# Value projection computed transposed and turned back on the PE, with a new side-unit schedule and split counting

A Trainium2 kernel in raw Bass, reviewed for correctness before it was run.

## The reference

~~~python
import numpy as np
import jax
import jax.numpy as jnp
def _softmax(x, axis=-1):
    return jax.nn.softmax(x, axis=axis)
def _gelu(x):
    return jax.nn.gelu(x, approximate=True)
def _silu(x):
    return jax.nn.silu(x)
def _sigmoid(x):
    return jax.nn.sigmoid(x)
def _layernorm(x, axis=-1, eps=1e-05):
    m = jnp.mean(x, axis=axis, keepdims=True)
    v = jnp.var(x, axis=axis, keepdims=True)
    return (x - m) / jnp.sqrt(v + eps)
def _scatter_add(tgt, idx, src, axis=0):
    return tgt.at[idx].add(src)
def _segment_sum(src, seg, n):
    return jax.ops.segment_sum(src, seg, n)
kernel_name = 'mk_adj_preln_d1_adj_r2_b0ef6a'
def setup_inputs(seed: int=0):
    np.random.seed(seed)
    _w = jnp.asarray
    def _rec_inputs():
        import jax
        import jax.numpy as jnp
        _gk = jax.random.key(seed)
        x = 7.22e-05 + 1 * jax.random.normal(jax.random.fold_in(_gk, 1), (8, 1024, 512), jnp.float32)
        _a = jax.random.bernoulli(jax.random.fold_in(_gk, 2), 0.0078125, (8, 1024, 1024))
        _a = jnp.logical_or(_a, jnp.swapaxes(_a, -1, -2))
        _a = jnp.logical_or(_a, jnp.eye(1024, dtype=bool))
        _af = _a.astype(jnp.float32)
        _af = _af * jax.random.uniform(jax.random.fold_in(_gk, 3), (8, 1024, 1024), jnp.float32, 0.05, 4.42607)
        adj = _af
        return (x, adj)
    x, adj = _rec_inputs()
    def _L0_gnn_setup():
        import jax, jax.numpy as jnp
        import numpy as np
        NUM_HEADS = 16
        key = jax.random.key(seed)
        ks = jax.random.split(key, 7)
        B, N, D = (16, 256, 512)
        return {'x': jax.random.normal(ks[0], (B, N, D), dtype=jnp.float32), 'spatial_encoding': jax.random.normal(ks[1], (B, N, N), dtype=jnp.float32), 'edge_encoding': jax.random.normal(ks[2], (B, N, N), dtype=jnp.float32), 'Wq': jax.random.normal(ks[3], (D, D), dtype=jnp.float32) * D ** (-0.5), 'Wk': jax.random.normal(ks[4], (D, D), dtype=jnp.float32) * D ** (-0.5), 'Wv': jax.random.normal(ks[5], (D, D), dtype=jnp.float32) * D ** (-0.5), 'Wo': jax.random.normal(ks[6], (D, D), dtype=jnp.float32) * D ** (-0.5)}
    _L0_gnn_all = _L0_gnn_setup()
    _L0_gnn_in = {k: v for k, v in _L0_gnn_all.items() if k in ('Wq', 'Wk', 'Wv', 'Wo')}
    del _L0_gnn_all
    return {'x': x, 'adj': adj, 'L0_gnn_Wq': _L0_gnn_in['Wq'], 'L0_gnn_Wk': _L0_gnn_in['Wk'], 'L0_gnn_Wv': _L0_gnn_in['Wv'], 'L0_gnn_Wo': _L0_gnn_in['Wo']}
def reference(x, adj, L0_gnn_Wq, L0_gnn_Wk, L0_gnn_Wv, L0_gnn_Wo):
    import jax
    import jax.numpy as jnp
    def _L0_gnn_ref(x, spatial_encoding, edge_encoding, Wq, Wk, Wv, Wo):
        import jax, jax.numpy as jnp
        import numpy as np
        NUM_HEADS = 16
        B, N, D = x.shape
        H = NUM_HEADS
        hd = D // H
        scale = D ** (-0.5)
        def split_heads(t):
            return t.reshape(B, N, H, hd).transpose(0, 2, 1, 3)
        q = split_heads(x @ Wq.T)
        k = split_heads(x @ Wk.T)
        v = split_heads(x @ Wv.T)
        bias = (spatial_encoding + edge_encoding)[:, None]
        a = jnp.einsum('bhnd,bhmd->bhnm', q, k) * scale + bias
        row_nonzero = jnp.any(a != 0, axis=-1, keepdims=True)
        a = jnp.where(row_nonzero, a, -jnp.inf)
        p = jax.nn.softmax(a, axis=-1)
        p = jnp.where(jnp.isnan(p), 0.0, p)
        o = jnp.einsum('bhnm,bhmd->bhnd', p, v)
        o = o.transpose(0, 2, 1, 3).reshape(B, N, D)
        return o @ Wo.T
    h = jnp.maximum(_layernorm(x, axis=-1), 0.0)
    x = x + _L0_gnn_ref(h, adj, adj, L0_gnn_Wq, L0_gnn_Wk, L0_gnn_Wv, L0_gnn_Wo)
    return x
_drawn_inputs = setup_inputs
def setup_inputs(seed=0):
    import zlib
    import numpy as np
    out = dict(_drawn_inputs(seed))
    spreads = {}
    factors = {'L0_gnn_Wq': 3.005, 'L0_gnn_Wk': 2.957}
    for name, (base, spread) in spreads.items():
        noise = np.random.default_rng([zlib.crc32(name.encode()), seed]).standard_normal(out[name].shape)
        drawn = base * np.exp(spread * noise) if base else spread * noise
        out[name] = jnp.asarray(drawn.astype(out[name].dtype))
    for name, factor in factors.items():
        out[name] = (out[name] * factor).astype(out[name].dtype)
    return out
~~~

## The kernel before

This version passed the check below.

~~~python
from contextlib import ExitStack
import concourse.bass as bass
from concourse import mybir
F32 = mybir.dt.float32
F32R = mybir.dt.float32r
ALU = mybir.AluOpType
ACT = mybir.ActivationFunctionType
P = 128
B, N, D = 8, 1024, 512
H = 16
HD = D // H
J = P // HD
G = H // J
T = N // P
KC = D // P
SLOTS = T * 8
BSLOTS = G * SLOTS
STEPS = G * T * J
EPS = 1e-5
SCALE = D ** -0.5
BIG = 3.0e38
T_LAG = 10
PV_LAG = 12
DVE_BLOCKS = (0, 3, 6)
TAIL = PV_LAG + 5
def plan():
    parts = []
    for g in range(G):
        where = {("q", 1): (0, 1, 2, 3), ("rT", 1): (13,), ("rB", 1): (16,), ("rT", 0): (45,), ("rB", 0): (48,)}
        if g == 0:
            where.update({("k", 0): (5, 6, 7, 8), ("v", 0): (9, 10, 11, 12), ("k", 1): (49, 50, 51, 52),
                          ("v", 1): (53, 54, 55, 56), ("q", 0): (57, 58, 59, 60)})
            for t in range(T):
                where["o", t] = tuple(17 + int(0.84 * (4 * t + p)) for p in range(4))
        elif g == G - 1:
            where.update({("k", 0): (22, 23, 24, 25), ("v", 0): (27, 28, 29, 30), ("k", 1): (34, 35, 36, 37),
                          ("v", 1): (39, 40, 41, 42), ("q", 0): (49, 50, 51, 52)})
            for t in range(T):
                where["hT", t] = ((5, 6, 7, 8, 17, 18, 19, 20)[t],)
        else:
            where.update({("k", 0): (18, 19, 21, 22), ("v", 0): (24, 26, 28, 30), ("k", 1): (32, 34, 35, 36),
                          ("v", 1): (38, 40, 42, 44), ("q", 0): (50, 51, 53, 54)})
        for unit, slots in sorted(where.items(), key=lambda kv: kv[1][0]):
            for p, s in enumerate(slots):
                parts.append((g * SLOTS + s, g, unit, p, p == len(slots) - 1))
    return parts
PLAN = plan()
def exists(g, unit, first, last):
    if first and g == 0 and (unit[0] == "o" or unit in (("rT", 1), ("rB", 1))):
        return False
    return not (last and g == G - 1 and (unit == ("q", 0) or unit[0] in ("hT", "k", "v")))
def ranks(first, last):
    order = [(g, u) for _, g, u, p, _ in PLAN if p == 0 and exists(g, u, first, last)]
    return {x: n for n, x in enumerate(order)}
RANK = {(f, la): ranks(f, la) for f in (False, True) for la in (False, True)}
UNITS = len(RANK[False, False])
FIRST_UNITS = len(RANK[True, False])
HEAD = [("hT", t) for t in range(T)] + [("k", 0), ("v", 0), ("k", 1), ("v", 1), ("q", 0)]
HEAD_UNITS = len(HEAD)
W_ORDER = "kvq"
LACK = UNITS - FIRST_UNITS
def fed(b, g, unit):
    if unit == ("q", 1):
        return b, g
    return (b, g + 1) if g + 1 < G else (b + 1, 0)
def adj_gnn(nc, x, adj, wq, wk, wv, wo, ident_in, pick_in, out):
    with ExitStack() as ctx:
        def sb(name, shape, dt=F32):
            return ctx.enter_context(nc.sbuf_tensor(name, shape, dt))
        def psum(name, shape):
            return ctx.enter_context(nc.psum_tensor(name, shape, F32))
        def sem(name):
            return ctx.enter_context(nc.semaphore(name))
        ident = sb("ident", [P, P])
        pick = sb("pick", [32, 4, P], F32R)
        half = sb("half", [P, 1])
        w_part = sb("w_part", [P, 2, 2, KC, P], F32R)
        wo_sb = sb("wo_sb", [P, KC, D])
        xbuf = sb("xbuf", [P, 4, D])
        stats = sb("stats", [P, 6])
        moments = sb("moments", [P, 4, 2])
        rstd = sb("rstd", [P, 4])
        var_eps = sb("var_eps", [P, 4])
        hT_hi = sb("hT_hi", [P, KC, N], F32R)
        hT_lo = sb("hT_lo", [P, KC, N], F32R)
        part_hi = sb("part_hi", [P, D], F32R)
        part_lo = sb("part_lo", [P, D], F32R)
        k_stack = sb("k_stack", [P, 2, J, N], F32R)
        q_stack = sb("q_stack", [P, J, N], F32R)
        v_sb = sb("v_sb", [P, 2, T, P])
        adj_sb = sb("adj_sb", [P, T, N])
        probs = sb("probs", [P, 2, J, N])
        probsT = sb("probsT", [P, 4, J * P])
        neg_max = sb("neg_max", [P, 2, T * J])
        row_sum = sb("row_sum", [P, 2, T * J])
        keep = sb("keep", [P, 16])
        rinv_parts = sb("rinv_parts", [P, 32], F32R)
        rT = sb("rT", [32, P], F32R)
        oT = sb("oT", [P, G, N])
        scores = psum("scores", [P, 2, N])
        blockT = psum("blockT", [P, 2, J * P])
        o_acc = psum("o_acc", [P, D])
        side = psum("side", [P, D])
        w_split = {n: nc.dram_tensor(f"w{n}_split", (2, KC, P, D), F32, kind="Internal").ap() for n in "qkv"}
        w_whole = {"k": probs[:, 0, 0:2, :], "v": probs[:, 0, 2:4, :], "q": probs[:, 1, 0:2, :]}
        w_whole = {n: w.rearrange("p a (c o) -> p (a c) o", o=D) for n, w in w_whole.items()}
        w_hi = {"k": k_stack[:, 0, 0:2, :], "v": k_stack[:, 1, 0:2, :], "q": q_stack[:, 0:2, :]}
        w_lo = {"k": k_stack[:, 0, 2:4, :], "v": k_stack[:, 1, 2:4, :], "q": q_stack[:, 2:4, :]}
        w_hi = {n: w.rearrange("p a (c o) -> p (a c) o", o=D) for n, w in w_hi.items()}
        w_lo = {n: w.rearrange("p a (c o) -> p (a c) o", o=D) for n, w in w_lo.items()}
        pick_whole = probs[0:32, 1, 2, 0:4 * P].rearrange("p (t o) -> p t o", o=P)
        const_loaded = sem("const_loaded")
        pick_loaded = sem("pick_loaded")
        pick_set = sem("pick_set")
        w_arrived = {n: sem(f"w{n}_arrived") for n in "qkv"}
        w_hi_set = sem("w_hi_set")
        w_lo_set = sem("w_lo_set")
        w_kept = {n: sem(f"w{n}_kept") for n in "qkv"}
        half_set = sem("half_set")
        passed = sem("passed")
        wo_loaded = sem("wo_loaded")
        w_loaded = [sem(f"w_loaded{i}") for i in range(2)]
        adj_loaded = [sem(f"adj_loaded{t}") for t in range(T)]
        x_loaded = [sem(f"x_loaded{i}") for i in range(4)]
        stats_done = sem("stats_done")
        moments_done = sem("moments_done")
        eps_added = sem("eps_added")
        rstd_done = sem("rstd_done")
        normed = sem("normed")
        side_computed = sem("side_computed")
        hi_split = sem("hi_split")
        side_retired = sem("side_retired")
        k_stacked = [sem(f"k_stacked{c}") for c in range(2)]
        q_stacked = [sem(f"q_stacked{c}") for c in range(2)]
        qk_done = sem("qk_done")
        max_done = sem("max_done")
        exp_done = sem("exp_done")
        block_done = sem("block_done")
        act_brought = sem("act_brought")
        dve_brought = sem("dve_brought")
        pv_done = sem("pv_done")
        o_brought = sem("o_brought")
        r_step = sem("r_step")
        r_ready = sem("r_ready")
        y_stored = [sem(f"y_stored{i}") for i in range(4)]
        block = ctx.enter_context(nc.Block())
        def wait(eng, s, value):
            if not isinstance(value, int) or value > 0:
                eng.wait_ge(s, value)
        def wait_apart(eng, s, value):
            wait(eng, s, value)
            if not isinstance(value, int):
                eng.sem_inc(passed, 1)
        def unit_index(b, first, last, g, unit):
            r = RANK[first, last][g, unit]
            if first:
                return HEAD_UNITS + r
            return b * UNITS + (HEAD_UNITS - LACK) + r
        def w_use(b, g, n):
            return b * G * 3 + g * 3 + W_ORDER.index(n), (g * 3 + W_ORDER.index(n)) % 2
        def w_count(b, g, n):
            return (b * G * 3 // 2 + (g * 3 + W_ORDER.index(n)) // 2 + 1) * 32 if isinstance(b, int) else (
                b * (G * 3 // 2) + (g * 3 + W_ORDER.index(n)) // 2 + 1) * 32
        def end_index(n):
            return (B - 1) * UNITS + (HEAD_UNITS - LACK) + len(RANK[False, True]) + n
        def brought(eng, i_tile, mi):
            if mi in DVE_BLOCKS:
                wait(eng, dve_brought, i_tile * len(DVE_BLOCKS) + DVE_BLOCKS.index(mi) + 1)
            else:
                acts = [m for m in range(8) if m not in DVE_BLOCKS]
                wait(eng, act_brought, i_tile * len(acts) + acts.index(mi) + 1)
        def bodies(eng, body, tail):
            body(0, True, False)
            with eng.Fori(1, B - 1) as b:
                body(b, False, False)
            body(B - 1, False, True)
            tail()
        def units_ending(kap, first, last):
            return [(g, u) for s, g, u, _, end in PLAN if s == kap and end and exists(g, u, first, last)]
        @block.sync
        def _(sp):
            def load_x(b, t, after_norm):
                if after_norm:
                    if t >= 4:
                        wait_apart(sp, y_stored[t % 4], (b * 2 + 1) * 16)
                sp.dma_start(xbuf[:, t % 4, :], x[b, t * P:(t + 1) * P, :]).then_inc(x_loaded[t % 4], 16)
            def load_w(b, g, n):
                slot = w_use(b, g, n)[1]
                for part in range(2):
                    sp.dma_start(w_part[:, slot, part, :, :].bitcast(F32),
                                 w_split[n][part].rearrange("c p o -> p c o")[:, :, g * P:(g + 1) * P]
                                 ).then_inc(w_loaded[slot], 16)
            def stack_k(buf, c, index):
                wait_apart(sp, side_retired, index + 1)
                for j in range(J):
                    for quad, part in enumerate((part_hi, part_lo, part_hi, part_lo)):
                        sp.dma_start(k_stack[quad * HD:(quad + 1) * HD, buf, j, c * D:(c + 1) * D].bitcast(F32),
                                     part[j * HD:(j + 1) * HD, :].bitcast(F32)).then_inc(k_stacked[c], 16)
            def stack_q(c, index, used):
                wait_apart(sp, side_retired, index + 1)
                wait_apart(sp, qk_done, used)
                for j in range(J):
                    for quad, part in enumerate((part_hi, part_hi, part_lo, part_lo)):
                        sp.dma_start(q_stack[quad * HD:(quad + 1) * HD, j, c * D:(c + 1) * D].bitcast(F32),
                                     part[j * HD:(j + 1) * HD, :].bitcast(F32)).then_inc(q_stacked[c], 16)
            def store_y(b, t, index):
                wait_apart(sp, side_retired, index + 1)
                sp.dma_start(out[b, t * P:(t + 1) * P, :], xbuf[:, t % 4, :]).then_inc(y_stored[t % 4], 16)
            sp.dma_start(ident[:, :], ident_in).then_inc(const_loaded, 16)
            for t in range(4):
                load_x(0, t, False)
            for n in W_ORDER:
                w = {"q": wq, "k": wk, "v": wv}[n]
                sp.dma_start(w_whole[n], w.rearrange("(c p) o -> p c o", p=P)).then_inc(w_arrived[n], 16)
            sp.dma_start(pick_whole, pick_in).then_inc(pick_loaded, 16)
            for i, n in enumerate(W_ORDER):
                wait(sp, w_hi_set, i + 1)
                sp.dma_start(w_split[n][0].rearrange("c p o -> p c o"), w_hi[n].bitcast(F32)).then_inc(w_kept[n], 16)
                wait(sp, w_lo_set, i + 1)
                sp.dma_start(w_split[n][1].rearrange("c p o -> p c o"), w_lo[n].bitcast(F32)).then_inc(w_kept[n], 16)
            for t in range(T):
                if t >= 4:
                    wait(sp, side_computed, t - 3)
                    load_x(0, t, False)
            for n in "kv":
                wait(sp, w_kept[n], 32)
                load_w(0, 0, n)
            for t in range(T):
                sp.dma_start(adj_sb[:, t, :], adj[0, t * P:(t + 1) * P, :]).then_inc(adj_loaded[t], 16)
            wait(sp, w_kept["q"], 32)
            stack_k(0, 0, HEAD.index(("k", 0)))
            wait(sp, side_computed, HEAD.index(("k", 1)) + 1)
            load_w(0, 0, "q")
            stack_k(0, 1, HEAD.index(("k", 1)))
            wait(sp, side_computed, HEAD.index(("v", 1)) + 1)
            load_w(0, 1, "k")
            stack_q(0, HEAD.index(("q", 0)), 0)
            sp.dma_start(wo_sb[:, :, :], wo.rearrange("(c p) o -> p c o", p=P)).then_inc(wo_loaded, 16)
            def body(b, first, last):
                for kap in range(BSLOTS):
                    g, lam = kap // SLOTS, kap % SLOTS
                    for gu, u in units_ending(kap - 1, first, last):
                        index = unit_index(b, first, last, gu, u)
                        bf, gf = fed(b, gu, u)
                        if u[0] == "k":
                            stack_k((gu + 1) % 2, u[1], index)
                        if u[0] == "q":
                            stack_q(u[1], index, b * STEPS + gu * T * J + (T * J // 2 if u[1] == 0 else 0))
                        if u in (("k", 1), ("q", 1), ("v", 1)):
                            nb, ng, nn = bf, gf, {"k": "q", "v": "k", "q": "v"}[u[0]]
                            if u[0] != "k":
                                nb, ng = (bf, gf + 1) if gf + 1 < G else (bf + 1, 0)
                            if not (last and (ng == 0)):
                                wait_apart(sp, side_computed, index + 1)
                                load_w(nb, ng, nn)
                        if u[0] == "o":
                            store_y(b - 1, u[1], index)
                            if u[1] < 4:
                                load_x(b - 1, u[1] + 4, True)
                        if u[0] == "hT" and u[1] < 4:
                            wait_apart(sp, side_computed, index + 1)
                            load_x(b + 1, u[1] + 4, False)
                    if g == G - 1 and not last and lam % 8 == 7:
                        t = lam // 8
                        wait_apart(sp, max_done, b * STEPS + (g * T + t) * J + J)
                        sp.dma_start(adj_sb[:, t, :], adj[b + 1, t * P:(t + 1) * P, :]).then_inc(adj_loaded[t], 16)
                    if g == 1 and lam in (10, 12, 14, 16) and not last:
                        t = (lam - 10) // 2
                        if not first:
                            wait_apart(sp, y_stored[t], b * 2 * 16)
                        load_x(b + 1, t, False)
                    if g == G - 1 and lam in (52, 54, 56, 58):
                        t = (lam - 52) // 2
                        if last:
                            wait_apart(sp, y_stored[t], b * 2 * 16)
                        else:
                            wait_apart(sp, side_computed, unit_index(b, first, last, g, ("hT", t + 4)) + 1)
                        load_x(b, t, True)
            def tail():
                for t in range(T):
                    store_y(B - 1, t, end_index(2 + t))
                    if t < 4:
                        load_x(B - 1, t + 4, True)
                for i in range(4):
                    wait_apart(sp, y_stored[i], B * 2 * 16)
            bodies(sp, body, tail)
        @block.tensor
        def _(pe):
            def side_part(b, g, unit, p, end, index):
                kind, c = unit
                if p == 0:
                    wait(pe, side_retired, index)
                if kind == "hT":
                    wait(pe, normed, b * T + c + 1)
                    for i in range(KC):
                        last = nc.tensor.transpose(side[:, i * P:(i + 1) * P],
                                                   xbuf[:, c % 4, i * P:(i + 1) * P], ident[:, :])
                elif kind in ("k", "q"):
                    if p == 0 and not (kind, c) == ("q", 1):
                        wait(pe, w_loaded[w_use(b, g, kind)[1]], w_count(b, g, kind))
                    slot = w_use(b, g, kind)[1]
                    for n, (w, h) in enumerate(((0, hT_hi), (0, hT_lo), (1, hT_hi))):
                        last = nc.tensor.matmul(side[:, :], w_part[:, slot, w, p, :], h[:, p, c * D:(c + 1) * D],
                                                start=p == 0 and n == 0, stop=p == KC - 1 and n == 2)
                elif kind == "v":
                    slot = w_use(b, g, kind)[1]
                    if p == 0:
                        wait(pe, w_loaded[slot], w_count(b, g, kind))
                    rows = slice((c * 4 + p) * P, (c * 4 + p + 1) * P)
                    for i in range(KC):
                        for n, (h, w) in enumerate(((hT_hi, 0), (hT_hi, 1), (hT_lo, 0))):
                            last = nc.tensor.matmul(side[:, p * P:(p + 1) * P], h[:, i, rows], w_part[:, slot, w, i, :],
                                                    start=i == 0 and n == 0, stop=i == KC - 1 and n == 2)
                elif kind == "rT":
                    wait(pe, r_ready, b * G * 2 + g * 2 + c + 1)
                    last = nc.tensor.transpose(side[0:32, 0:P], rinv_parts[:, :].bitcast(F32), ident[:, :])
                elif kind == "rB":
                    for i in range(4):
                        last = nc.tensor.matmul(side[:, i * P:(i + 1) * P], pick[:, i, :], rT[:, :],
                                                start=True, stop=True)
                elif kind == "o":
                    last = nc.tensor.matmul(side[:, :], oT[:, p, c * P:(c + 1) * P], wo_sb[:, p, :],
                                            start=p == 0, stop=p == KC - 1)
                if end:
                    last.then_inc(side_computed, 1)
            def transposes(tile, t, mi):
                if mi == 0:
                    wait(pe, exp_done, tile * J + J)
                if mi >= 2:
                    brought(pe, tile, mi - 2)
                else:
                    brought(pe, tile - 1, mi + 6)
                for j in range(J):
                    last = nc.tensor.transpose(blockT[:, mi % 2, j * P:(j + 1) * P],
                                               probs[:, t % 2, j, mi * P:(mi + 1) * P], ident[:, :])
                last.then_inc(block_done, 1)
            def products(tile, half_index, gi, t, mi):
                brought(pe, tile, mi)
                if mi == 0 and t % 4 == 0:
                    wait(pe, o_brought, half_index)
                for j in range(J):
                    last = nc.tensor.matmul(o_acc[j * HD:(j + 1) * HD, (t % 4) * P:(t % 4 + 1) * P],
                                            v_sb[:, gi % 2, mi, j * HD:(j + 1) * HD],
                                            probsT[:, mi % 4, j * P:(j + 1) * P],
                                            start=mi == 0, stop=mi == 7, tile_position=(0, j * HD))
                last.then_inc(pv_done, 1)
            wait(pe, const_loaded, 16)
            for n, unit in enumerate(HEAD):
                for p in range(1 if unit[0] == "hT" else 4):
                    side_part(0, 0, unit, p, unit[0] == "hT" or p == 3, n)
            def body(b, first, last):
                for kap in range(BSLOTS + (TAIL if last else 0)):
                    g, t, mi = kap // SLOTS, kap % SLOTS // 8, kap % 8
                    if kap < BSLOTS and mi % 2 == 0:
                        j = mi // 2
                        s = kap // 2
                        if t % 4 == 0 and j == 0:
                            wait(pe, q_stacked[t // 4], (b * G + g + 1) * 16 * J * 4)
                        if t == 0 and j == 0:
                            for c in range(2):
                                wait(pe, k_stacked[c], (b * G + g + 1) * 16 * J * 4)
                        wait(pe, exp_done, b * STEPS + s - 1)
                        for c in range(2):
                            mm = nc.tensor.matmul(scores[:, s % 2, c * D:(c + 1) * D],
                                                  q_stack[:, j, t * P:(t + 1) * P],
                                                  k_stack[:, g % 2, j, c * D:(c + 1) * D], start=True, stop=True)
                        mm.then_inc(qk_done, 1)
                    i = kap - T_LAG
                    if not (first and i < 0) and i < BSLOTS:
                        transposes(b * G * T + i // 8, i // 8 % T, i % 8)
                    for s, gu, u, p, end in PLAN:
                        if s != kap or not exists(gu, u, first, last):
                            continue
                        if u[0] == "hT":
                            bb, gg = b + 1, 0
                        elif u[0] in ("k", "q", "v"):
                            bb, gg = fed(b, gu, u)
                        elif u in (("rT", 1), ("rB", 1)):
                            bb, gg = b, gu - 1
                        else:
                            bb, gg = b, gu
                        side_part(bb, gg, u, p, end, unit_index(b, first, last, gu, u))
                    if kap % 2 == PV_LAG % 2:
                        continue
                    for i in (kap - PV_LAG - 1, kap - PV_LAG):
                        if not (first and i < 0) and i < BSLOTS:
                            products(b * G * T + i // 8, b * G * 2 + i // 32, i // SLOTS % G, i // 8 % T, i % 8)
            def tail():
                for n, unit in enumerate([("rT", 1), ("rB", 1)] + [("o", t) for t in range(T)]):
                    for p in range(4 if unit[0] == "o" else 1):
                        side_part(B - 1, G - 1, unit, p, unit[0] != "o" or p == 3, end_index(n))
            wait(pe, wo_loaded, 16)
            wait(pe, pick_set, 1)
            bodies(pe, body, tail)
        @block.scalar
        def _(act):
            def retire(b, g, unit, index):
                kind, c = unit
                if kind == "hT":
                    act.wait_ge(side_computed, index + 1)
                    nc.scalar.activation(hT_hi[:, :, c * P:(c + 1) * P],
                                         side[:, :].rearrange("p (i n) -> p i n", i=KC), ACT.Relu
                                         ).then_inc(hi_split, 1)
                elif kind == "v":
                    act.wait_ge(side_computed, index + 1)
                    nc.scalar.activation(v_sb[:, g % 2, c * 4:(c + 1) * 4, :],
                                         side[:, :].rearrange("p (i n) -> p i n", i=4), ACT.Copy
                                         ).then_inc(side_retired, 1)
                elif kind == "k":
                    act.wait_ge(side_computed, index + 1)
                    if c == 0:
                        wait(act, q_stacked[1], (b * G + g) * 16 * J * 4)
                    else:
                        wait(act, k_stacked[0], (b * G + g + 1) * 16 * J * 4)
                    nc.scalar.activation(part_hi[:, :], side[:, :], ACT.Copy).then_inc(hi_split, 1)
                elif kind == "q":
                    act.wait_ge(side_computed, index + 1)
                    wait(act, k_stacked[1] if c == 0 else q_stacked[0], (b * G + g + 1) * 16 * J * 4)
                    nc.scalar.activation(part_hi[:, :], side[:, :], ACT.Copy, scale=SCALE / 2).then_inc(hi_split, 1)
            def bring(tile, mi):
                act.wait_ge(block_done, tile * 8 + mi + 1)
                wait(act, pv_done, tile * 8 + mi - 3)
                nc.scalar.activation(probsT[:, mi % 4, :], blockT[:, mi % 2, :], ACT.Copy).then_inc(act_brought, 1)
            def bring_o(half_index, pv_count, o_used):
                act.wait_ge(pv_done, pv_count)
                wait(act, side_computed, o_used)
                nc.scalar.activation(oT[:, half_index // 2 % G, half_index % 2 * D:(half_index % 2 + 1) * D],
                                     o_acc[:, :], ACT.Copy).then_inc(o_brought, 1)
            for n in W_ORDER:
                wait(act, w_arrived[n], 16)
                nc.scalar.activation(w_hi[n], w_whole[n], ACT.Copy).then_inc(w_hi_set, 1)
            for n, unit in enumerate(HEAD):
                retire(0, 0, unit, n)
            def body(b, first, last):
                for kap in range(BSLOTS + (TAIL if last else 0)):
                    g, t, mi = kap // SLOTS, kap % SLOTS // 8, kap % 8
                    i = kap - T_LAG
                    if i % 8 not in DVE_BLOCKS and not (first and i < 0) and i < BSLOTS:
                        bring(b * G * T + i // 8, i % 8)
                    if kap < BSLOTS and mi % 2 == 1:
                        j, s = mi // 2, kap // 2
                        act.wait_ge(max_done, b * STEPS + s + 1)
                        if j == 0:
                            wait(act, block_done, (b * G * T + g * T + t - 1) * 8)
                        nc.scalar.activation(probs[:, t % 2, j, :], scores[:, s % 2, :], ACT.Exp,
                                             bias=neg_max[:, g % 2, t * J + j:t * J + j + 1], scale=-1.0,
                                             accum_out=row_sum[:, g % 2, t * J + j:t * J + j + 1]
                                             ).then_inc(exp_done, 1)
                    i = kap - PV_LAG
                    if i % 32 == 31 and not (first and i < 0) and i < BSLOTS:
                        hh = i // 32
                        o_used = 0
                        if hh == 0 and not first:
                            o_used = unit_index(b, first, last, 0, ("o", T - 1)) + 1
                        bring_o(hh, (b * BSLOTS) + i + 1, o_used)
                    for gu, u in units_ending(kap, first, last):
                        bb, gg = fed(b, gu, u) if u[0] in ("k", "q", "v") else (b, gu)
                        retire(bb, gg, u, unit_index(b, first, last, gu, u))
            bodies(act, body, lambda: None)
        @block.vector
        def _(dve):
            def norm_stats(b, t):
                slot = t % 4
                wait_apart(dve, moments_done, b * T + t)
                dve.wait_ge(x_loaded[slot], norm_loads(b, t))
                nc.vector.bn_stats(stats[:, :], xbuf[:, slot, :]).then_inc(stats_done, 1)
                wait_apart(dve, stats_done, b * T + t + 1)
                nc.vector.bn_aggr(moments[:, slot, :], stats[:, :]).then_inc(moments_done, 1)
            def norm_loads(b, t):
                before = 0 if isinstance(b, int) and b == 0 else 4 * b - 2
                return (before + t // 4 + 1) * 16
            def normalise(b, t):
                slot = t % 4
                dve.wait_ge(rstd_done, b * T + t + 1)
                nc.vector.tensor_scalar(xbuf[:, slot, :], xbuf[:, slot, :], moments[:, slot, 0:1],
                                        rstd[:, slot:slot + 1], ALU.subtract, ALU.mult).then_inc(normed, 1)
            def retire(b, g, unit, index):
                kind, c = unit
                if kind in ("k", "q"):
                    dve.wait_ge(hi_split, split_count(b, g, kind, c))
                    nc.vector.scalar_tensor_tensor(part_lo[:, :], side[:, :], 1.0 if kind == "k" else SCALE / 2,
                                                   part_hi[:, :].bitcast(F32), ALU.mult, ALU.subtract
                                                   ).then_inc(side_retired, 1)
                elif kind == "hT":
                    dve.wait_ge(hi_split, split_count(b, g, kind, c))
                    nc.vector.scalar_tensor_tensor(hT_lo[:, :, c * P:(c + 1) * P],
                                                   side[:, :].rearrange("p (i n) -> p i n", i=KC), 0.0,
                                                   hT_hi[:, :, c * P:(c + 1) * P].bitcast(F32),
                                                   ALU.max, ALU.subtract).then_inc(side_retired, 1)
                elif kind == "rT":
                    dve.wait_ge(side_computed, index + 1)
                    nc.vector.tensor_copy(rT[:, :], side[0:32, 0:P]).then_inc(side_retired, 1)
                elif kind == "rB":
                    dve.wait_ge(side_computed, index + 1)
                    dve.wait_ge(o_brought, (b * G + g) * 2 + c + 1)
                    o_half = oT[:, g % G, c * D:(c + 1) * D]
                    nc.vector.tensor_tensor(o_half, side[:, :], o_half, ALU.mult).then_inc(side_retired, 1)
                elif kind == "o":
                    dve.wait_ge(side_computed, index + 1)
                    dve.wait_ge(x_loaded[c % 4], sum_loads(b, c))
                    nc.vector.tensor_tensor(xbuf[:, c % 4, :], side[:, :], xbuf[:, c % 4, :],
                                            ALU.add).then_inc(side_retired, 1)
            def split_count(b, g, kind, c):
                if kind == "hT":
                    return b * (T + G * 4) + c + 1
                return b * (T + G * 4) + T + g * 4 + {("k", 0): 0, ("k", 1): 1, ("q", 0): 2, ("q", 1): 3}[kind, c] + 1
            def sum_loads(b, t):
                if isinstance(b, int) and b == B - 1:
                    return (b * 4 + 2 + t // 4 + 1) * 16
                return (b * 4 + 4 + t // 4 + 1) * 16
            def invert(b, g, c, transposed):
                half_index = (b * G + g) * 2 + c
                cols = slice(16 * c, 16 * c + 16)
                dve.wait_ge(exp_done, (b * G + g) * T * J + 16 * (c + 1))
                wait(dve, side_computed, transposed)
                rinv_lo = rinv_parts[:, 16:32].bitcast(F32)
                nc.vector.reciprocal(rinv_lo, row_sum[:, g % 2, cols]).then_inc(r_step, 1)
                nc.vector.tensor_scalar(keep[:, :], neg_max[:, g % 2, cols], 0.0, None,
                                        ALU.not_equal).then_inc(r_step, 1)
                dve.wait_ge(r_step, half_index * 5 + 2)
                nc.vector.scalar_tensor_tensor(keep[:, :], row_sum[:, g % 2, cols], float(N), keep[:, :],
                                               ALU.is_lt, ALU.max).then_inc(r_step, 1)
                dve.wait_ge(r_step, half_index * 5 + 3)
                nc.vector.tensor_tensor(rinv_lo, rinv_lo, keep[:, :], ALU.mult).then_inc(r_step, 1)
                dve.wait_ge(r_step, half_index * 5 + 4)
                nc.vector.tensor_copy(rinv_parts[:, 0:16], rinv_lo).then_inc(r_step, 1)
                dve.wait_ge(r_step, half_index * 5 + 5)
                nc.vector.tensor_tensor(rinv_parts[:, 16:32], rinv_lo, rinv_parts[:, 0:16].bitcast(F32),
                                        ALU.subtract).then_inc(r_ready, 1)
            nc.vector.memset(half[:, :], -0.5).then_inc(half_set, 1)
            dve.wait_ge(pick_loaded, 16)
            nc.vector.tensor_copy(pick[:, :, :], pick_whole).then_inc(pick_set, 1)
            for t in range(4):
                norm_stats(0, t)
                normalise(0, t)
            for i, n in enumerate(W_ORDER):
                dve.wait_ge(w_hi_set, i + 1)
                nc.vector.tensor_tensor(w_lo[n], w_whole[n], w_hi[n].bitcast(F32), ALU.subtract).then_inc(w_lo_set, 1)
            for t in range(4):
                retire(0, 0, ("hT", t), t)
                norm_stats(0, t + 4)
                normalise(0, t + 4)
            for n, unit in enumerate(HEAD[4:]):
                retire(0, 0, unit, 4 + n)
            def body(b, first, last):
                for kap in range(BSLOTS + (TAIL if last else 0)):
                    g, t, mi = kap // SLOTS, kap % SLOTS // 8, kap % 8
                    lam = kap % SLOTS
                    if kap < BSLOTS and mi % 2 == 0:
                        j, s = mi // 2, kap // 2
                        wait_apart(dve, qk_done, b * STEPS + s + 1)
                        if g == 0 and j == 0:
                            wait_apart(dve, adj_loaded[t], (b + 1) * 16)
                        nc.vector.tensor_tensor_reduce(
                            out=scores[:, s % 2, :], in0=scores[:, s % 2, :], in1=adj_sb[:, t, :], scale=-2.0,
                            scalar=BIG, op0=ALU.add, op1=ALU.min,
                            accum_out=neg_max[:, g % 2, t * J + j:t * J + j + 1]).then_inc(max_done, 1)
                    i = kap - T_LAG
                    if i % 8 in DVE_BLOCKS and not (first and i < 0) and i < BSLOTS:
                        tile, m = b * G * T + i // 8, i % 8
                        dve.wait_ge(block_done, tile * 8 + m + 1)
                        wait(dve, pv_done, tile * 8 + m - 3)
                        nc.vector.tensor_copy(probsT[:, m % 4, :], blockT[:, m % 2, :]).then_inc(dve_brought, 1)
                    for s, gu, u, _, _ in PLAN:
                        if u[0] == "rT" and s - 2 == kap and exists(gu, u, first, last):
                            gg = gu - 1 if u[1] == 1 else gu
                            invert(b, gg, u[1], rt_last(b, first, last, gu, u))
                    if last and kap == BSLOTS + 11:
                        invert(b, G - 1, 1, unit_index(b, first, last, G - 1, ("rT", 0)) + 1)
                    if not last:
                        for t2 in range(T):
                            hs = [s for s, gu, u, _, _ in PLAN if u == ("hT", t2)][0]
                            if hs - 6 == kap:
                                norm_stats(b + 1, t2)
                            if hs - 3 == kap:
                                normalise(b + 1, t2)
                    for gu, u in units_ending(kap, first, last):
                        bb, gg = (b, gu)
                        if u[0] in ("k", "q", "v"):
                            bb, gg = fed(b, gu, u)
                        elif u[0] == "hT":
                            bb = b + 1
                        elif u[0] == "rB" and u[1] == 1:
                            bb, gg = (b, gu - 1) if gu > 0 else (b - 1, G - 1)
                        elif u[0] == "o":
                            bb = b - 1
                        retire(bb, gg, u, unit_index(b, first, last, gu, u))
            def rt_last(b, first, last, gu, u):
                if u == ("rT", 0):
                    if first and gu == 0:
                        return 0
                    return unit_index(b, first, last, gu, ("rT", 1)) + 1
                if gu > 0:
                    return unit_index(b, first, last, gu - 1, ("rT", 0)) + 1
                return b * UNITS + (HEAD_UNITS - LACK) - (UNITS - RANK[False, False][G - 1, ("rT", 0)]) + 1
            def tail():
                retire(B - 1, G - 1, ("rT", 1), end_index(0))
                retire(B - 1, G - 1, ("rB", 1), end_index(1))
                for t in range(T):
                    retire(B - 1, G - 1, ("o", t), end_index(2 + t))
            bodies(dve, body, tail)
        @block.gpsimd
        def _(pool):
            pool.wait_ge(half_set, 1)
            with pool.Fori(0, B) as b:
                for t in range(T):
                    slot = t % 4
                    wait_apart(pool, moments_done, b * T + t + 1)
                    nc.gpsimd.tensor_scalar(var_eps[:, slot:slot + 1], moments[:, slot, 1:2], EPS, None,
                                            ALU.add).then_inc(eps_added, 1)
                    pool.wait_ge(eps_added, b * T + t + 1)
                    nc.gpsimd.tensor_tensor(rstd[:, slot:slot + 1], var_eps[:, slot:slot + 1], half[:, :],
                                            ALU.pow).then_inc(rstd_done, 1)
def kernel(x, adj, L0_gnn_Wq, L0_gnn_Wk, L0_gnn_Wv, L0_gnn_Wo):
    import numpy as np
    import concourse.bacc as bacc
    from concourse.bass_utils import run_bass_kernel_spmd
    pick = np.zeros((2, 4, J, 4, J, HD), np.float32)
    for t in range(4):
        for j in range(J):
            pick[:, t, j, t, j] = 1
    arrays = {
        "x": np.ascontiguousarray(x), "adj": np.ascontiguousarray(adj),
        "wqT": np.ascontiguousarray(np.transpose(L0_gnn_Wq)), "wkT": np.ascontiguousarray(np.transpose(L0_gnn_Wk)),
        "wvT": np.ascontiguousarray(np.transpose(L0_gnn_Wv)), "woT": np.ascontiguousarray(np.transpose(L0_gnn_Wo)),
        "ident": np.eye(P, dtype=np.float32), "pick": pick.reshape(2 * 4 * J, 4, P),
    }
    arrays = {f"in_{n}": a for n, a in arrays.items()}
    nc = bacc.Bacc("TRN2", target_bir_lowering=False, num_devices=1)
    aps = [nc.dram_tensor(n, a.shape, mybir.dt.from_np(a.dtype), kind="ExternalInput").ap() for n, a in arrays.items()]
    out = nc.dram_tensor("out", (B, N, D), F32, kind="ExternalOutput").ap()
    adj_gnn(nc, *aps, out)
    r = run_bass_kernel_spmd(nc, [arrays], core_ids=[0])
    return r.results[0]["out"]
~~~

## The change

The value projection now uses the same weight-stationary, 512-column float32r matmuls as k and q. It produces v transposed in a "vT" unit, parks it in `v_sb`, and a "v" unit turns it back with four PE transposes. The side units are spread more evenly over the 64 slots of each group, so output projections start earlier and k for the next batch starts after half of the hT tiles. `hi_split` waits are numbered from the schedule itself, and `bring_o` waits only for the output tiles that read the half it overwrites.

~~~diff
--- before.py
+++ after.py
@@ -23,42 +23,49 @@
 PV_LAG = 12
 DVE_BLOCKS = (0, 3, 6)
 TAIL = PV_LAG + 5
 def plan():
+    def four(s):
+        return s, s + 1, s + 2, s + 3
+    def three(s):
+        return s, s + 1, s + 1, s + 2
     parts = []
     for g in range(G):
-        where = {("q", 1): (0, 1, 2, 3), ("rT", 1): (13,), ("rB", 1): (16,), ("rT", 0): (45,), ("rB", 0): (48,)}
+        where = {("q", 1): four(2), ("rT", 1): (13,), ("rB", 1): (15,), ("rT", 0): (45,), ("rB", 0): (47,)}
         if g == 0:
-            where.update({("k", 0): (5, 6, 7, 8), ("v", 0): (9, 10, 11, 12), ("k", 1): (49, 50, 51, 52),
-                          ("v", 1): (53, 54, 55, 56), ("q", 0): (57, 58, 59, 60)})
+            where.update({("k", 0): four(16), ("vT", 0): four(24), ("v", 0): (28,), ("k", 1): four(32),
+                          ("vT", 1): four(37), ("v", 1): (41,), ("q", 0): four(48)})
             for t in range(T):
-                where["o", t] = tuple(17 + int(0.84 * (4 * t + p)) for p in range(4))
+                where["o", t] = three((7, 10, 21, 29, 42, 53, 56, 59)[t])
         elif g == G - 1:
-            where.update({("k", 0): (22, 23, 24, 25), ("v", 0): (27, 28, 29, 30), ("k", 1): (34, 35, 36, 37),
-                          ("v", 1): (39, 40, 41, 42), ("q", 0): (49, 50, 51, 52)})
+            where.update({("k", 0): four(18), ("vT", 0): four(31), ("v", 0): (35,), ("k", 1): four(36),
+                          ("vT", 1): four(41), ("v", 1): (48,), ("q", 0): four(50)})
             for t in range(T):
-                where["hT", t] = ((5, 6, 7, 8, 17, 18, 19, 20)[t],)
+                where["hT", t] = ((7, 9, 11, 16, 23, 25, 27, 29)[t],)
         else:
-            where.update({("k", 0): (18, 19, 21, 22), ("v", 0): (24, 26, 28, 30), ("k", 1): (32, 34, 35, 36),
-                          ("v", 1): (38, 40, 42, 44), ("q", 0): (50, 51, 53, 54)})
+            where.update({("k", 0): four(18), ("vT", 0): four(24), ("v", 0): (29,), ("k", 1): four(32),
+                          ("vT", 1): four(38), ("v", 1): (43,), ("q", 0): four(50)})
         for unit, slots in sorted(where.items(), key=lambda kv: kv[1][0]):
             for p, s in enumerate(slots):
                 parts.append((g * SLOTS + s, g, unit, p, p == len(slots) - 1))
     return parts
 PLAN = plan()
 def exists(g, unit, first, last):
     if first and g == 0 and (unit[0] == "o" or unit in (("rT", 1), ("rB", 1))):
         return False
-    return not (last and g == G - 1 and (unit == ("q", 0) or unit[0] in ("hT", "k", "v")))
+    return not (last and g == G - 1 and (unit == ("q", 0) or unit[0] in ("hT", "k", "vT", "v")))
 def ranks(first, last):
     order = [(g, u) for _, g, u, p, _ in PLAN if p == 0 and exists(g, u, first, last)]
     return {x: n for n, x in enumerate(order)}
 RANK = {(f, la): ranks(f, la) for f in (False, True) for la in (False, True)}
 UNITS = len(RANK[False, False])
 FIRST_UNITS = len(RANK[True, False])
-HEAD = [("hT", t) for t in range(T)] + [("k", 0), ("v", 0), ("k", 1), ("v", 1), ("q", 0)]
+HEAD = [("hT", t) for t in range(T)] + [("k", 0), ("vT", 0), ("v", 0), ("k", 1), ("vT", 1), ("v", 1), ("q", 0)]
 HEAD_UNITS = len(HEAD)
 W_ORDER = "kvq"
+SPLIT = ("hT", "k", "q")
+HEAD_SPLITS = sum(u[0] in SPLIT for u in HEAD)
+SPLITS = [x for x in RANK[False, False] if x[1][0] in SPLIT]
 LACK = UNITS - FIRST_UNITS
 def fed(b, g, unit):
     if unit == ("q", 1):
         return b, g
@@ -155,8 +162,10 @@
             r = RANK[first, last][g, unit]
             if first:
                 return HEAD_UNITS + r
             return b * UNITS + (HEAD_UNITS - LACK) + r
+        def split_index(b, g, unit):
+            return HEAD_SPLITS + b * len(SPLITS) + SPLITS.index((g, unit))
         def w_use(b, g, n):
             return b * G * 3 + g * 3 + W_ORDER.index(n), (g * 3 + W_ORDER.index(n)) % 2
         def w_count(b, g, n):
             return (b * G * 3 // 2 + (g * 3 + W_ORDER.index(n)) // 2 + 1) * 32 if isinstance(b, int) else (
@@ -231,9 +240,9 @@
             stack_k(0, 0, HEAD.index(("k", 0)))
             wait(sp, side_computed, HEAD.index(("k", 1)) + 1)
             load_w(0, 0, "q")
             stack_k(0, 1, HEAD.index(("k", 1)))
-            wait(sp, side_computed, HEAD.index(("v", 1)) + 1)
+            wait(sp, side_computed, HEAD.index(("vT", 1)) + 1)
             load_w(0, 1, "k")
             stack_q(0, HEAD.index(("q", 0)), 0)
             sp.dma_start(wo_sb[:, :, :], wo.rearrange("(c p) o -> p c o", p=P)).then_inc(wo_loaded, 16)
             def body(b, first, last):
@@ -245,10 +254,10 @@
                         if u[0] == "k":
                             stack_k((gu + 1) % 2, u[1], index)
                         if u[0] == "q":
                             stack_q(u[1], index, b * STEPS + gu * T * J + (T * J // 2 if u[1] == 0 else 0))
-                        if u in (("k", 1), ("q", 1), ("v", 1)):
-                            nb, ng, nn = bf, gf, {"k": "q", "v": "k", "q": "v"}[u[0]]
+                        if u in (("k", 1), ("q", 1), ("vT", 1)):
+                            nb, ng, nn = bf, gf, {"k": "q", "vT": "k", "q": "v"}[u[0]]
                             if u[0] != "k":
                                 nb, ng = (bf, gf + 1) if gf + 1 < G else (bf + 1, 0)
                             if not (last and (ng == 0)):
                                 wait_apart(sp, side_computed, index + 1)
@@ -294,24 +303,20 @@
                     wait(pe, normed, b * T + c + 1)
                     for i in range(KC):
                         last = nc.tensor.transpose(side[:, i * P:(i + 1) * P],
                                                    xbuf[:, c % 4, i * P:(i + 1) * P], ident[:, :])
-                elif kind in ("k", "q"):
-                    if p == 0 and not (kind, c) == ("q", 1):
-                        wait(pe, w_loaded[w_use(b, g, kind)[1]], w_count(b, g, kind))
-                    slot = w_use(b, g, kind)[1]
-                    for n, (w, h) in enumerate(((0, hT_hi), (0, hT_lo), (1, hT_hi))):
+                elif kind in ("k", "q", "vT"):
+                    n = kind[0]
+                    slot = w_use(b, g, n)[1]
+                    if p == 0 and unit != ("q", 1):
+                        wait(pe, w_loaded[slot], w_count(b, g, n))
+                    for i, (w, h) in enumerate(((0, hT_hi), (0, hT_lo), (1, hT_hi))):
                         last = nc.tensor.matmul(side[:, :], w_part[:, slot, w, p, :], h[:, p, c * D:(c + 1) * D],
-                                                start=p == 0 and n == 0, stop=p == KC - 1 and n == 2)
+                                                start=p == 0 and i == 0, stop=p == KC - 1 and i == 2)
                 elif kind == "v":
-                    slot = w_use(b, g, kind)[1]
-                    if p == 0:
-                        wait(pe, w_loaded[slot], w_count(b, g, kind))
-                    rows = slice((c * 4 + p) * P, (c * 4 + p + 1) * P)
-                    for i in range(KC):
-                        for n, (h, w) in enumerate(((hT_hi, 0), (hT_hi, 1), (hT_lo, 0))):
-                            last = nc.tensor.matmul(side[:, p * P:(p + 1) * P], h[:, i, rows], w_part[:, slot, w, i, :],
-                                                    start=i == 0 and n == 0, stop=i == KC - 1 and n == 2)
+                    for i in range(4):
+                        last = nc.tensor.transpose(side[:, i * P:(i + 1) * P], v_sb[:, g % 2, c * 4 + i, :],
+                                                   ident[:, :])
                 elif kind == "rT":
                     wait(pe, r_ready, b * G * 2 + g * 2 + c + 1)
                     last = nc.tensor.transpose(side[0:32, 0:P], rinv_parts[:, :].bitcast(F32), ident[:, :])
                 elif kind == "rB":
@@ -345,10 +350,10 @@
                                             start=mi == 0, stop=mi == 7, tile_position=(0, j * HD))
                 last.then_inc(pv_done, 1)
             wait(pe, const_loaded, 16)
             for n, unit in enumerate(HEAD):
-                for p in range(1 if unit[0] == "hT" else 4):
-                    side_part(0, 0, unit, p, unit[0] == "hT" or p == 3, n)
+                for p in range(1 if unit[0] in ("hT", "v") else 4):
+                    side_part(0, 0, unit, p, unit[0] in ("hT", "v") or p == 3, n)
             def body(b, first, last):
                 for kap in range(BSLOTS + (TAIL if last else 0)):
                     g, t, mi = kap // SLOTS, kap % SLOTS // 8, kap % 8
                     if kap < BSLOTS and mi % 2 == 0:
@@ -372,9 +377,9 @@
                         if s != kap or not exists(gu, u, first, last):
                             continue
                         if u[0] == "hT":
                             bb, gg = b + 1, 0
-                        elif u[0] in ("k", "q", "v"):
+                        elif u[0] in ("k", "q", "vT", "v"):
                             bb, gg = fed(b, gu, u)
                         elif u in (("rT", 1), ("rB", 1)):
                             bb, gg = b, gu - 1
                         else:
@@ -400,8 +405,13 @@
                     act.wait_ge(side_computed, index + 1)
                     nc.scalar.activation(hT_hi[:, :, c * P:(c + 1) * P],
                                          side[:, :].rearrange("p (i n) -> p i n", i=KC), ACT.Relu
                                          ).then_inc(hi_split, 1)
+                elif kind == "vT":
+                    act.wait_ge(side_computed, index + 1)
+                    nc.scalar.activation(v_sb[:, g % 2, c * 4:(c + 1) * 4, :],
+                                         side[:, :].rearrange("p (i n) -> p i n", i=4), ACT.Copy
+                                         ).then_inc(side_retired, 1)
                 elif kind == "v":
                     act.wait_ge(side_computed, index + 1)
                     nc.scalar.activation(v_sb[:, g % 2, c * 4:(c + 1) * 4, :],
                                          side[:, :].rearrange("p (i n) -> p i n", i=4), ACT.Copy
@@ -449,13 +459,13 @@
                     i = kap - PV_LAG
                     if i % 32 == 31 and not (first and i < 0) and i < BSLOTS:
                         hh = i // 32
                         o_used = 0
-                        if hh == 0 and not first:
-                            o_used = unit_index(b, first, last, 0, ("o", T - 1)) + 1
+                        if hh in (0, 1) and not first:
+                            o_used = unit_index(b, first, last, 0, ("o", 4 * hh + 3)) + 1
                         bring_o(hh, (b * BSLOTS) + i + 1, o_used)
                     for gu, u in units_ending(kap, first, last):
-                        bb, gg = fed(b, gu, u) if u[0] in ("k", "q", "v") else (b, gu)
+                        bb, gg = fed(b, gu, u) if u[0] in ("k", "q", "vT", "v") else (b, gu)
                         retire(bb, gg, u, unit_index(b, first, last, gu, u))
             bodies(act, body, lambda: None)
         @block.vector
         def _(dve):
@@ -473,17 +483,17 @@
                 slot = t % 4
                 dve.wait_ge(rstd_done, b * T + t + 1)
                 nc.vector.tensor_scalar(xbuf[:, slot, :], xbuf[:, slot, :], moments[:, slot, 0:1],
                                         rstd[:, slot:slot + 1], ALU.subtract, ALU.mult).then_inc(normed, 1)
-            def retire(b, g, unit, index):
+            def retire(b, g, unit, index, split=0):
                 kind, c = unit
                 if kind in ("k", "q"):
-                    dve.wait_ge(hi_split, split_count(b, g, kind, c))
+                    dve.wait_ge(hi_split, split + 1)
                     nc.vector.scalar_tensor_tensor(part_lo[:, :], side[:, :], 1.0 if kind == "k" else SCALE / 2,
                                                    part_hi[:, :].bitcast(F32), ALU.mult, ALU.subtract
                                                    ).then_inc(side_retired, 1)
                 elif kind == "hT":
-                    dve.wait_ge(hi_split, split_count(b, g, kind, c))
+                    dve.wait_ge(hi_split, split + 1)
                     nc.vector.scalar_tensor_tensor(hT_lo[:, :, c * P:(c + 1) * P],
                                                    side[:, :].rearrange("p (i n) -> p i n", i=KC), 0.0,
                                                    hT_hi[:, :, c * P:(c + 1) * P].bitcast(F32),
                                                    ALU.max, ALU.subtract).then_inc(side_retired, 1)
@@ -499,12 +509,8 @@
                     dve.wait_ge(side_computed, index + 1)
                     dve.wait_ge(x_loaded[c % 4], sum_loads(b, c))
                     nc.vector.tensor_tensor(xbuf[:, c % 4, :], side[:, :], xbuf[:, c % 4, :],
                                             ALU.add).then_inc(side_retired, 1)
-            def split_count(b, g, kind, c):
-                if kind == "hT":
-                    return b * (T + G * 4) + c + 1
-                return b * (T + G * 4) + T + g * 4 + {("k", 0): 0, ("k", 1): 1, ("q", 0): 2, ("q", 1): 3}[kind, c] + 1
             def sum_loads(b, t):
                 if isinstance(b, int) and b == B - 1:
                     return (b * 4 + 2 + t // 4 + 1) * 16
                 return (b * 4 + 4 + t // 4 + 1) * 16
@@ -536,13 +542,14 @@
             for i, n in enumerate(W_ORDER):
                 dve.wait_ge(w_hi_set, i + 1)
                 nc.vector.tensor_tensor(w_lo[n], w_whole[n], w_hi[n].bitcast(F32), ALU.subtract).then_inc(w_lo_set, 1)
             for t in range(4):
-                retire(0, 0, ("hT", t), t)
+                retire(0, 0, ("hT", t), t, t)
                 norm_stats(0, t + 4)
                 normalise(0, t + 4)
-            for n, unit in enumerate(HEAD[4:]):
-                retire(0, 0, unit, 4 + n)
+            for n, unit in enumerate(HEAD):
+                if n >= 4:
+                    retire(0, 0, unit, n, sum(u[0] in SPLIT for u in HEAD[:n]))
             def body(b, first, last):
                 for kap in range(BSLOTS + (TAIL if last else 0)):
                     g, t, mi = kap // SLOTS, kap % SLOTS // 8, kap % 8
                     lam = kap % SLOTS
@@ -569,23 +576,24 @@
                         invert(b, G - 1, 1, unit_index(b, first, last, G - 1, ("rT", 0)) + 1)
                     if not last:
                         for t2 in range(T):
                             hs = [s for s, gu, u, _, _ in PLAN if u == ("hT", t2)][0]
-                            if hs - 6 == kap:
+                            if hs - 5 == kap:
                                 norm_stats(b + 1, t2)
                             if hs - 3 == kap:
                                 normalise(b + 1, t2)
                     for gu, u in units_ending(kap, first, last):
                         bb, gg = (b, gu)
-                        if u[0] in ("k", "q", "v"):
+                        if u[0] in ("k", "q", "vT", "v"):
                             bb, gg = fed(b, gu, u)
                         elif u[0] == "hT":
                             bb = b + 1
                         elif u[0] == "rB" and u[1] == 1:
                             bb, gg = (b, gu - 1) if gu > 0 else (b - 1, G - 1)
                         elif u[0] == "o":
                             bb = b - 1
-                        retire(bb, gg, u, unit_index(b, first, last, gu, u))
+                        retire(bb, gg, u, unit_index(b, first, last, gu, u),
+                               split_index(b, gu, u) if u[0] in SPLIT else 0)
             def rt_last(b, first, last, gu, u):
                 if u == ("rT", 0):
                     if first and gu == 0:
                         return 0
~~~

## The check

The check is the build for the chip, then a run in the instruction-level simulator with its race detector on. The run must end, and the outputs must be finite and agree with the reference within bounds. The ways it can end:

A. it passes
B. a data race: two accesses to the same memory (SBUF, PSUM or DRAM) that nothing orders, a PSUM bank conflict among them
C. a semaphore race: a wait that different increments can meet, or an increment or clear that is not ordered with a wait and can change what the wait sees
D. deadlock or hang: instructions wait on each other for ever, whether the build finds the cycle, the simulator stops, or the run times out
E. NaN or inf turns up in an output or on the way
F. wrong values: finite, but they differ from the reference by more than the check allows
G. a read of memory that was never written or still holds another tile's data, or an access out of bounds
H. the build refuses the kernel: no space, an operand or instruction that the hardware rules do not allow, or a check of the builder such as low-precision accumulation
I. the chip stops the program with an error

## The review, before the run

**`side` bank.** There is one PSUM bank, so units must not overlap.
- Group 0 runs q1 2–5, o0 7–9, o1 10–12, rT1 13, rB1 15, k0 16–19, o2 21–23, vT0 24–27, v0 28, o3 29–31, k1 32–35, vT1 37–40, v1 41, o4 42–44, rT0 45, rB0 47, q0 48–51, o5 53–55, o6 56–58, o7 59–61.
- Groups 1–2 and group 3 are disjoint too. Group 3 has vT1 41–44, rT0 45, rB0 47, v1 48, q0 50–53.
- Each unit opens with `wait(pe, side_retired, index)`. ACT and DVE therefore increment `side_retired` in one forced order, and no two accessors share the bank.

**`v_sb`, now written twice.**
- ACT writes vT and increments `side_retired`. PE's "v" waits for that count, transposes, and increments `side_computed`. ACT then overwrites.
- The buffer has parity (g+1)%2, last read by products of group g-1. Those end at slot 11, and the earliest vT starts at slot 24, in PE order.
- Products of the next group start after slot 12. PE has by then waited on a later unit (rT0 at 45, or q0 at 50), which covers v1's retirement.

**Layout.** side = w_part.T @ hT gives [o, n]. Four 128-column blocks go to tiles c*4+i, and each transpose gives [n, o] as `products` expects. The three hi/lo terms are the same, and all transpose operands are F32.

**Unit counts.**
- HEAD_UNITS is 15 and LACK is 10 (eight o, rT1, rB1).
- Every lacking unit lies in group 0, so `b * UNITS + (HEAD_UNITS - LACK) + r` stays consistent with the first batch. The gu == 0 formula in `rt_last` holds as well.

**`hi_split`.**
- HEAD_SPLITS is 11 and SPLITS has 24 entries. Head k0, k1 and q0 get 8, 9 and 10, and the first body q1 waits for 12.
- ACT increments in plan order. In the last batch the missing units come after q1 of group 3, so earlier numbers do not move.
- `HEAD_SPLITS + b * len(SPLITS)` puts the integer on the left of a loop expression. The old code already used `4 * b - 2`, so reflected operators are likely supported.

**Early o units.** o0 and o1 now precede rB1. They read columns 0–255 of `oT`, half 0, whose last rB was slot 47 of the previous group 3. ACT's bring_o at slot 11 writes `oT[:, 3, 512:1024]`, which is disjoint. o4 at 42 follows rB1.

**`oT` reuse.** hh=0 at slot 43 waits for o3 (ends 31). hh=1 at slot 75 waits for o7 (ends 61). Later halves follow on ACT.

**hT interleaved with k0.**
- k0 and vT0 read columns 0–511, from hT0–3 (done by 16). k1 and vT1 start at 36 and 41, after hT7 at 29.
- The old batch's last reader, q1, ends at 5, before hT0 at 7.
- Stats run at hs-5 and normalise at hs-3. normalise(3) is at 13 and stats(7) at 24, so `moments` and `rstd` are not overwritten early.
- x tiles 4–7 load after hT0–3 (SP slots 8, 10, 12, 17). Their stats start at 18.

**Weights.** The "k" load follows vT1, the last reader of that slot; the new "v" transposes read no weights. Per-slot order and `w_count` are unchanged, and `kind[0]` maps vT to "v".

**`part_hi`/`part_lo`.** The order k0, k1, q0, q1 is kept, so the stacked-semaphore waits still name the previous user.

**Deadlock.** Every unit waits for retirements from earlier slots. rB waits on bring_o four slots before it (43→47, 11→15), and rT on invert two slots before. In the body SP waits only on units already ended, stored tiles, or earlier `qk_done` or max steps. In the head, q weights load after k1, and q0's ACT wait on `k_stacked[1]` is met by the preceding `stack_k`.

**Least trusted place.** The renumbered `hi_split` and unit indices under the symbolic loop variable. They came out consistent at the first, middle and last batches.

A 88%, B 3%, C 2%, D 3%, E 0.5%, F 1.5%, G 0.5%, H 1%, I 0.5%

Forecast: A.

## The result

The version passed the check.

## Why

The run shows that this version passes. No earlier try and no run with a part left out is shown, so each "would have" below is counted from the code and was not run.

**`side` bank.** All side units share one bank, and each opens with `wait(pe, side_retired, index)`. The index of "v" is one above that of "vT" when nothing lies between them. In group 3, `rT` 0 and `rB` 0 lie between "vT" 1 and "v" 1, and the index covers them too. So PE does not overwrite `side` before the previous unit's reader is done. "vT" also needed its own retirement in ACT; without that increment, PE would wait for ever at the next unit.

**`v_sb` written twice.** ACT stores the transposed values and increments `side_retired`. PE's "v" waits for that count, transposes, and increments `side_computed`. Only then does ACT overwrite the same bytes. The old contents of that parity were last read by products at slot 11 of the group. The first "vT" is at slot 24 or later in PE order, and ACT waits on its `side_computed`. The first product to read the new values is at slot 13 of the next group. By then PE has opened q0, whose index covers the retirement of "v" 1.

**`hi_split` numbers.** Group 3 now puts k0 (slot 18) between hT3 (16) and hT4 (23).
- `split_index` gives k0 a wait of 29 + 24b and hT4 a wait of 30 + 24b. That is the order of ACT's increments.
- The removed `split_count` would have given k0 33 + 24b, the count that hT7 completes. DVE stands at k0's retirement. PE, at hT4, needs k0's `side_retired` before it can feed ACT. The old numbers would have hung there.

**`bring_o`.** The o units now end at slot 61, while the first half is brought at slot 43.
- The new line waits for `("o", 4 * hh + 3)`: o3 (ends 31) for hh=0, and o7 for hh=1 at slot 75.
- The old wait for `T - 1` at slot 43 would have been a cycle. ACT stands at slot 43 waiting for o7. PE, at slot 45, opens the products of i = 32, which wait for `o_brought` to count that same half, so it does not reach o7.
- The new waits add little. Before slot 43 ACT has already waited on "vT" 1 and "v" 1, which come after o3. Before slot 75 it has waited on q1 of group 1, which comes after o7.

**Early o units.** o0 and o1 run before `rB` 1, but read columns 0–255 of `oT`. Those belong to half 0, finished by `rB` 0 at slot 47 of the previous group 3. `bring_o` at slot 11 writes columns 512–1023. An o4 placed before `rB` 1 would have read group 3 values not yet normalised, or not yet brought.

**hT against k and vT.** k0 and "vT" 0 read columns 0–511, complete after hT3 at 16. k1 and "vT" 1 start at 36 and 41, after hT7 at 29. Starting k1 before hT7 would have mixed two batches.

**Counts over trips.** `HEAD_UNITS` is 15 and `LACK` is 10, so the first body ends at UNITS + 5 and trip b=1 starts at UNITS + 5 + r. `HEAD_SPLITS` is 11, and there are 24 splits per batch.

The evidence does not settle whether the new schedule is faster, how large the margin within the bounds was, or which of the waits are needed.

## On a chip

The simulator pass leaves open the speed of the new schedule and the exact values of float32r matmuls and fp32 transposes on silicon; no chip run of this kernel is shown. The Trainium skill's page "PSUM — Partial Sum Buffer" says the chip does not arbitrate two engines on one bank and quadrant but reports an error. Here, by the code, the semaphore waits around `side`, `scores`, `blockT` and `o_acc`, together with each engine's program order, have to prevent that.

## The review in hindsight

The forecast was right. Laying out the side units by slot (group 0 in full, group 3 in part) carried much of it: with disjoint slots and `wait(pe, side_retired, index)` at each unit's start, most of the `v_sb`, `hT` and `oT` questions reduce to the order of units on PE. Counting `hi_split` as 11 in the head and 24 per batch closed the other main risk.

One step was left as a likelihood. The review wrote "The old code already used `4 * b - 2`, so reflected operators are likely supported." That shows an integer multiplied by a loop expression. `HEAD_SPLITS + b * len(SPLITS)` needs an integer added on the left, which that example does not show. The pass settled it.

The review also checked the new `bring_o` line only as it stands. It did not note that ACT's earlier retire waits already cover o3 and o7, nor that the old `T - 1` would have made a cycle with the later o units. Neither gap affected the letter.

## What to carry to other kernels

When a static schedule is reordered, recount every semaphore number that encoded the old order. Here the interleaving of k0 with the hT units made the old `hi_split` formula unusable, and deriving the number from the schedule list kept it in step with the increments.

Check each wait placed at a fixed slot against the new slot of what it waits for; a wait on work that has moved later can close a cycle between in-order engines.

Where a buffer is reused in place as scratch, follow write, read and second write through one chain of semaphores, and also find the last reader of the old contents and the first reader of the new.
